# Filler matmuls on TensorE during the start of the norm and FFN phase, to keep the array clock up

A Trainium2 kernel in raw Bass, reviewed for correctness before it was run.

## The reference

~~~python
import numpy as np
import jax
import jax.numpy as jnp
def _softmax(x, axis=-1):
    return jax.nn.softmax(x, axis=axis)
def _gelu(x):
    return jax.nn.gelu(x, approximate=True)
def _silu(x):
    return jax.nn.silu(x)
def _sigmoid(x):
    return jax.nn.sigmoid(x)
def _layernorm(x, axis=-1, eps=1e-05):
    m = jnp.mean(x, axis=axis, keepdims=True)
    v = jnp.var(x, axis=axis, keepdims=True)
    return (x - m) / jnp.sqrt(v + eps)
def _scatter_add(tgt, idx, src, axis=0):
    return tgt.at[idx].add(src)
def _segment_sum(src, seg, n):
    return jax.ops.segment_sum(src, seg, n)
kernel_name = 'mk_prb_d1_jaxref_r8_d067e6'
def setup_inputs(seed: int=0):
    np.random.seed(seed)
    _w = jnp.asarray
    def _L0_attn_setup():
        import jax, jax.numpy as jnp
        import numpy as np
        N_HEADS = 16
        D_HEAD = 128
        D_MODEL = 256
        MAXLEN = 256
        key = jax.random.key(seed)
        ks = jax.random.split(key, 9)
        b, t = (2, 256)
        hd = N_HEADS * D_HEAD
        init = 0.02
        return {'x': jax.random.normal(ks[0], (b, t, D_MODEL), dtype=jnp.float32), 'Wq': jax.random.normal(ks[1], (D_MODEL, hd), dtype=jnp.float32) * init, 'bq': jnp.zeros((hd,), dtype=jnp.float32), 'Wk': jax.random.normal(ks[2], (D_MODEL, hd), dtype=jnp.float32) * init, 'bk': jnp.zeros((hd,), dtype=jnp.float32), 'Wv': jax.random.normal(ks[3], (D_MODEL, hd), dtype=jnp.float32) * init, 'bv': jnp.zeros((hd,), dtype=jnp.float32), 'Wo': jax.random.normal(ks[4], (hd, D_MODEL), dtype=jnp.float32) * init, 'bo': jnp.zeros((D_MODEL,), dtype=jnp.float32)}
    _L0_attn_in = _L0_attn_setup()
    def _L0_ffn_setup():
        import jax, jax.numpy as jnp
        import numpy as np
        BLOCK_SIZE = 32
        HIDDEN_SIZE = 256
        MLP_DIM = 2048
        NVFP4_LUT = jnp.array([0.0, 0.5, 1.0, 1.5, 2.0, 3.0, 4.0, 6.0, 0.0, -0.5, -1.0, -1.5, -2.0, -3.0, -4.0, -6.0], dtype=jnp.float32)
        def dequant_nvfp4(W_packed, scales, block=BLOCK_SIZE):
            N = W_packed.shape[0]
            low = W_packed & 15
            high = W_packed >> 4 & 15
            idx = jnp.stack([low, high], axis=-1).reshape(N, -1)
            vals = NVFP4_LUT[idx]
            K = vals.shape[1]
            vals = vals.reshape(N, K // block, block) * scales[:, :, None]
            return vals.reshape(N, K)
        key = jax.random.key(seed)
        ks = jax.random.split(key, 7)
        x = jax.random.normal(ks[0], (4, 32, HIDDEN_SIZE), dtype=jnp.float32)
        gate_W_packed = jax.random.randint(ks[1], (MLP_DIM, HIDDEN_SIZE // 2), 0, 32, dtype=jnp.int32)
        gate_scales = jax.random.uniform(ks[2], (MLP_DIM, HIDDEN_SIZE // BLOCK_SIZE), dtype=jnp.float32) * 0.1 + 0.001
        up_W_packed = jax.random.randint(ks[3], (MLP_DIM, HIDDEN_SIZE // 2), 0, 32, dtype=jnp.int32)
        up_scales = jax.random.uniform(ks[4], (MLP_DIM, HIDDEN_SIZE // BLOCK_SIZE), dtype=jnp.float32) * 0.1 + 0.001
        down_W_packed = jax.random.randint(ks[5], (HIDDEN_SIZE, MLP_DIM // 2), 0, 32, dtype=jnp.int32)
        down_scales = jax.random.uniform(ks[6], (HIDDEN_SIZE, MLP_DIM // BLOCK_SIZE), dtype=jnp.float32) * 0.1 + 0.001
        return {'x': x, 'gate_W_packed': gate_W_packed, 'gate_scales': gate_scales, 'up_W_packed': up_W_packed, 'up_scales': up_scales, 'down_W_packed': down_W_packed, 'down_scales': down_scales}
    _L0_ffn_in = _L0_ffn_setup()
    _d = {'L0_attn_x': _L0_attn_in['x'], 'L0_attn_Wq': _L0_attn_in['Wq'], 'L0_attn_bq': _L0_attn_in['bq'], 'L0_attn_Wk': _L0_attn_in['Wk'], 'L0_attn_bk': _L0_attn_in['bk'], 'L0_attn_Wv': _L0_attn_in['Wv'], 'L0_attn_bv': _L0_attn_in['bv'], 'L0_attn_Wo': _L0_attn_in['Wo'], 'L0_attn_bo': _L0_attn_in['bo'], 'L0_ffn_gate_W_packed': _L0_ffn_in['gate_W_packed'], 'L0_ffn_gate_scales': _L0_ffn_in['gate_scales'], 'L0_ffn_up_W_packed': _L0_ffn_in['up_W_packed'], 'L0_ffn_up_scales': _L0_ffn_in['up_scales'], 'L0_ffn_down_W_packed': _L0_ffn_in['down_W_packed'], 'L0_ffn_down_scales': _L0_ffn_in['down_scales']}
    _x0 = _d['L0_attn_x']
    _d['L0_attn_x'] = jax.random.normal(jax.random.fold_in(jax.random.key(seed), 1), (2, 1024, 256), dtype=_x0.dtype)
    del _x0
    return _d
def reference(L0_attn_x, L0_attn_Wq, L0_attn_bq, L0_attn_Wk, L0_attn_bk, L0_attn_Wv, L0_attn_bv, L0_attn_Wo, L0_attn_bo, L0_ffn_gate_W_packed, L0_ffn_gate_scales, L0_ffn_up_W_packed, L0_ffn_up_scales, L0_ffn_down_W_packed, L0_ffn_down_scales):
    def _L0_attn_ref(x, Wq, bq, Wk, bk, Wv, bv, Wo, bo):
        import jax, jax.numpy as jnp
        import numpy as np
        N_HEADS = 16
        D_HEAD = 128
        D_MODEL = 256
        MAXLEN = 256
        b, t, _ = x.shape
        h, dh = (N_HEADS, D_HEAD)
        scale = 1.0 / np.sqrt(dh).astype(np.float32)
        q = (x @ Wq + bq).reshape(b, h, t, dh)
        k = (x @ Wk + bk).reshape(b, t, h, dh).transpose(0, 2, 3, 1)
        v = (x @ Wv + bv).reshape(b, t, h, dh).transpose(0, 2, 1, 3)
        logits = jnp.einsum('bhtd,bhds->bhts', q, k) * scale
        mask = jnp.triu(jnp.full((t, t), -jnp.inf, dtype=x.dtype), k=1)
        weights = jax.nn.softmax(logits + mask, axis=-1)
        out = jnp.einsum('bhts,bhsd->bhtd', weights, v)
        out = out.transpose(0, 2, 1, 3).reshape(b, t, h * dh)
        return out @ Wo + bo
    def _L0_ffn_ref(x, gate_W_packed, gate_scales, up_W_packed, up_scales, down_W_packed, down_scales):
        import jax, jax.numpy as jnp
        import numpy as np
        BLOCK_SIZE = 32
        HIDDEN_SIZE = 256
        MLP_DIM = 2048
        NVFP4_LUT = jnp.array([0.0, 0.5, 1.0, 1.5, 2.0, 3.0, 4.0, 6.0, 0.0, -0.5, -1.0, -1.5, -2.0, -3.0, -4.0, -6.0], dtype=jnp.float32)
        def dequant_nvfp4(W_packed, scales, block=BLOCK_SIZE):
            N = W_packed.shape[0]
            low = W_packed & 15
            high = W_packed >> 4 & 15
            idx = jnp.stack([low, high], axis=-1).reshape(N, -1)
            vals = NVFP4_LUT[idx]
            K = vals.shape[1]
            vals = vals.reshape(N, K // block, block) * scales[:, :, None]
            return vals.reshape(N, K)
        B, S, H = x.shape
        xt = x.reshape(B * S, H)
        Wg = dequant_nvfp4(gate_W_packed, gate_scales)
        Wu = dequant_nvfp4(up_W_packed, up_scales)
        Wd = dequant_nvfp4(down_W_packed, down_scales)
        gate = jnp.einsum('th,nh->tn', xt, Wg)
        up = jnp.einsum('th,nh->tn', xt, Wu)
        gelu = jnp.tanh(0.7978845608028654 * (gate + 0.044715 * gate ** 3)) * gate * 0.5 + gate * 0.5
        inter = gelu * up
        out = jnp.einsum('tn,hn->th', inter, Wd)
        return out.reshape(B, S, H)
    x = L0_attn_x
    xn = _layernorm(x, axis=-1)
    x = x + _L0_attn_ref(xn, L0_attn_Wq, L0_attn_bq, L0_attn_Wk, L0_attn_bk, L0_attn_Wv, L0_attn_bv, L0_attn_Wo, L0_attn_bo) + _L0_ffn_ref(xn, L0_ffn_gate_W_packed, L0_ffn_gate_scales, L0_ffn_up_W_packed, L0_ffn_up_scales, L0_ffn_down_W_packed, L0_ffn_down_scales)
    return x
_drawn_inputs = setup_inputs
def setup_inputs(seed=0):
    import zlib
    import numpy as np
    out = dict(_drawn_inputs(seed))
    spreads = {'L0_attn_bq': (0.0, 0.8),
     'L0_attn_bk': (0.0, 0.8),
     'L0_attn_bv': (0.0, 0.8),
     'L0_attn_bo': (0.0, 0.8)}
    factors = {'L0_attn_Wq': 8.0, 'L0_attn_Wk': 8.0, 'L0_attn_Wv': 8.0, 'L0_attn_Wo': 8.0}
    for name, (base, spread) in spreads.items():
        noise = np.random.default_rng([zlib.crc32(name.encode()), seed]).standard_normal(out[name].shape)
        drawn = base * np.exp(spread * noise) if base else spread * noise
        out[name] = jnp.asarray(drawn.astype(out[name].dtype))
    for name, factor in factors.items():
        out[name] = (out[name] * factor).astype(out[name].dtype)
    return out
~~~

## The kernel before

This version passed the check below.

Parts that the change does not touch are left out, as marked.

~~~python
from contextlib import ExitStack
import numpy as np
import concourse.bass as bass
from concourse import mybir
F32, F32R = mybir.dt.float32, mybir.dt.float32r
BF16, I32 = mybir.dt.bfloat16, mybir.dt.int32
ACT = mybir.ActivationFunctionType
ALU = mybir.AluOpType
AX = mybir.AxisListType
P = 128
BATCH, SEQ, DM = 2, 1024, 256
TOK = BATCH * SEQ
HEADS, DH = 16, 128
FF = 2048
QBLOCK = 32
KC = DM // P
NT = TOK // P
N = 512
EPS = 1e-5
SCALE = float(np.float32(1.0) / np.sqrt(np.float32(DH)))
GELU_A, GELU_B = 0.7978845608028654, 0.044715
LOADS = 4
WQ_AHEAD = 3
MASKED = -3.0e38
def flat(ap):
    return ap.rearrange("p a b -> p (a b)")
def split_matmul(nc, out, w_hi, w_lo, m_hi, m_lo, start, stop):
    nc.tensor.matmul(out, w_hi, m_hi, start=start, stop=False)
    nc.tensor.matmul(out, w_hi, m_lo, start=False, stop=False)
    return nc.tensor.matmul(out, w_lo, m_hi, start=False, stop=stop)
def wait(eng, sem, count):
    if isinstance(count, int) and count <= 0:
# ... lines 33 to 49 left out
def norm_and_ffn(nc, sh, d):
    NJ = FF // P
    TC = TOK // N
    BODY = 4 * TC
    GROUPS = BODY // 2
    W6 = 6 * P
    ps, acc, ident = sh["ps"], sh["acc"], sh["ident"]
    xn_hi, xn_lo = sh["xn_hi"], sh["xn_lo"]
    G = [ps[:, i, :] for i in (0, 1)]
    U = [ps[:, i, :] for i in (2, 3)]
    D = ps[:, 4:6, :]
    WT = ps[:, 6:8, :]
    with ExitStack() as c:
        sb = lambda name, shape, dt: c.enter_context(nc.sbuf_tensor(name, shape, dt))
        sem = lambda name: c.enter_context(nc.semaphore(name))
# ... lines 65 to 150 left out
        def _(pool):
# ... lines 152 to 157 left out
            nc.gpsimd.affine_select(out=ident[:], in_=ident[:], compare_op=ALU.not_equal, fill=1.0, base=0,
                                    pattern=[[-1, P]], channel_multiplier=1).then_inc(made, 1)
            for dst, value in ((sh["ident_b"], 0.0), (sh["mask_b"], 0.0), (sh["minus_one"], -1.0)):
                nc.gpsimd.memset(dst[:], value).then_inc(sh["masks_zeroed"], 1)
            pool.wait_ge(sh["masks_zeroed"], 3)
            for dst, op, fill in ((sh["ident_b"], ALU.not_equal, 1.0), (sh["mask_b"], ALU.is_ge, MASKED)):
                nc.gpsimd.affine_select(out=dst[:], in_=dst[:], compare_op=op, fill=fill, base=0,
                                        pattern=[[-1, P]], channel_multiplier=1).then_inc(sh["masks_made"], 1)
            def piece(j, part):
                if part == 0:
# ... lines 168 to 216 left out
            kv_low(nc, pool, sh, 1)
        @block.scalar
        def _(act):
            load_x(act, 0)
            load_raw(act, 1, 1)
            load_x(act, 2)
            def linear(j, parts):
                for part in parts:
                    if part == 0:
                        act.wait_ge(ints_done, j + 1)
                    wait(act, vals_done, j * 3 - (2, 2, 1, 0)[part])
                    if part == 0:
                        ins = nc.scalar.activation(over4[:], mag[:], ACT.Relu, bias=offsets[:, 0:1])
                    elif part == 1:
                        ins = nc.scalar.activation(over6[:], mag[:], ACT.Relu, bias=offsets[:, 1:2], scale=2.0)
                    elif part == 2:
                        ins = nc.scalar.activation(mag_f[:], mag[:], ACT.Copy)
                    else:
                        ins = nc.scalar.activation(half_sign[:], sgn[:], ACT.Identity, bias=offsets[:, 2:3],
                                                   scale=-0.125)
                    ins.then_inc(linear_done, 1)
            def weights_high(j, slot, downs):
                act.wait_ge(wt_done, j + 1)
                wait(act, down_done, downs)
                nc.scalar.activation(w_hi[:, slot, :, :].rearrange("p a b -> p (a b)"), flat(WT)[:, 0:W6],
                                     ACT.Copy).then_inc(wt_hi_done, 1)
            act.wait_ge(offsets_set, 4)
            linear(0, range(4))
            def xn_high(g):
                for b in (2 * g, 2 * g + 1):
                    act.wait_ge(xt_done, b + 1)
                    nc.scalar.activation(xn_hi[:, b % KC, g * N:(g + 1) * N], ps[:, xt_bank(b), :], ACT.Copy
                                         ).then_inc(xt_hi_done, 1)
            xn_high(0)
            xn_high(1)
            linear(1, range(4))
            weights_high(0, 0, 0)
            linear(2, (0, 1))
            weights_high(1, 1, 0)
            xn_high(2)
            linear(2, (2, 3))
            def hid_high(it, kk):
                act.wait_ge(hid_done, it * BODY + (kk + 1))
                wait(act, down_done, it * GROUPS + (kk // 2 - 1))
                nc.scalar.activation(hid_hi[:, kk % 4, :], hid[:, kk % 4, :], ACT.Copy
                                     ).then_inc(hid_hi_done, 1)
            def body(it, first):
                for kk in range(BODY):
                    k1 = it * BODY + (kk + 1)
                    act.wait_ge(gu_done, k1)
                    nc.scalar.activation(sq[:, kk % 2, :], G[kk % 2], ACT.Square, scale=float(np.sqrt(GELU_B))
                                         ).then_inc(sq_done, 1)
                    if not (first and kk == 0):
                        hid_high(it, kk - 1)
                    m = kk // 4
                    linear(it * 4 + (3 + m), ((), (0, 1), (2,), (3,))[kk % 4])
                    act.wait_ge(inner_done, k1)
                    nc.scalar.activation(th[:, kk % 2, :], inner[:, kk % 2, :], ACT.Tanh, scale=GELU_A
                                         ).then_inc(th_done, 1)
                    if first and kk == 0:
                        xn_high(3)
                    if kk % 4 == 3:
                        weights_high(it * 4 + (2 + m), (2 + m) % 4, it * GROUPS + TC * (m // 2))
            body(0, True)
            with act.Fori(1, NJ // 4) as it:
                body(it, False)
            hid_high(NJ // 4 - 1, BODY - 1)
            kv_high(nc, act, sh, 32)
        @block.vector
        def _(dve):
            def integers(j, slot):
                dve.wait_ge(raw_in[slot], (j >> 1) * 48 + 48)
                wait(dve, linear_done, j * 4)
                for dst, mask in ((mag, 7), (sgn, 8)):
                    pairs = dst[:].rearrange("p (k two) -> p k two", two=2)
                    nc.vector.tensor_scalar(pairs[:, :, 0], raw[:, slot, :], mask, None, ALU.bitwise_and)
                    last = nc.vector.tensor_scalar(pairs[:, :, 1], raw[:, slot, :], 4, mask,
                                                   ALU.logical_shift_right, ALU.bitwise_and)
                last.then_inc(ints_done, 1)
            def weights_low(j, slot):
                dve.wait_ge(wt_hi_done, j + 1)
                nc.vector.tensor_tensor(w_lo[:, slot, :, :].rearrange("p a b -> p (a b)"), flat(WT)[:, 0:W6],
                                        w_hi[:, slot, :, :].rearrange("p a b -> p (a b)").bitcast(F32),
                                        ALU.subtract).then_inc(wt_lo_done, 1)
            def statistics(g):
                tiles = range(4 * g, 4 * g + 4)
                dve.wait_ge(x_in[g], 16)
                for t in tiles:
                    nc.vector.bn_stats(stats[:, t, :], x_all[:, t, :]).then_inc(stats_done, 1)
                for t in tiles:
                    dve.wait_ge(stats_done, t + 1)
                    nc.vector.bn_aggr(mean_var[:, t, :], stats[:, t, :]).then_inc(mean_done, 1)
                dve.wait_ge(mean_done, 4 * g + 4)
                nc.vector.tensor_scalar(var_eps[:, 4 * g:4 * g + 4], mean_var[:, 4 * g:4 * g + 4, 1], EPS, None,
                                        ALU.add).then_inc(eps_done, 1)
            def rows(g):
                dve.wait_ge(rstd_done, g + 1)
                wait(dve, xt_done, KC * (g - 1))
                for t in range(4 * g, 4 * g + 4):
                    nc.vector.tensor_scalar(xn_rows[:, g % 2, t % 4, :], x_all[:, t, :], mean_var[:, t, 0:1],
                                            rstd[:, t:t + 1], ALU.subtract, ALU.mult).then_inc(rows_done, 1)
            def xn_low(g):
                for b in (2 * g, 2 * g + 1):
                    ch = b % KC
                    dve.wait_ge(xt_hi_done, b + 1)
                    nc.vector.tensor_tensor(xn_lo[:, ch, g * N:(g + 1) * N], ps[:, xt_bank(b), :],
                                            xn_hi[:, ch, g * N:(g + 1) * N].bitcast(F32), ALU.subtract
                                            ).then_inc(xt_lo_done, 1)
            statistics(0)
            integers(0, 0)
            statistics(1)
            rows(0)
            rows(1)
            integers(1, 1)
            xn_low(0)
            xn_low(1)
            statistics(2)
            weights_low(0, 0)
            rows(2)
            integers(2, 0)
            statistics(3)
            rows(3)
            weights_low(1, 1)
            xn_low(2)
            dve.wait_ge(bo_in, 16)
            def add_down(tc, count, fresh):
                dve.wait_ge(down_done, count)
                cols = slice(tc * N, (tc + 1) * N)
                if fresh:
                    for h in range(KC):
                        last = nc.vector.tensor_scalar(acc[:, h, cols], D[:, h, :], bo_col[:, h:h + 1], None,
                                                       ALU.add)
                else:
                    last = nc.vector.tensor_tensor(acc[:, :, cols], D, acc[:, :, cols], ALU.add)
                last.then_inc(acc_done, 1)
            def body(it, first):
                for kk in range(BODY):
                    s, k1 = kk % 2, it * BODY + (kk + 1)
                    dve.wait_ge(sq_done, k1)
                    nc.vector.scalar_tensor_tensor(inner[:, s, :], sq[:, s, :], 1.0, G[s], ALU.add, ALU.mult
                                                   ).then_inc(inner_done, 1)
                    if kk % 2 == 1 and not (first and kk == 1):
                        add_down((kk - 3) // 2 % TC, it * GROUPS + (kk - 1) // 2, first and kk < 2 * TC + 3)
                    if kk % 4 == 0:
                        integers(it * 4 + (3 + kk // 4), (3 + kk // 4) % 2)
                    dve.wait_ge(th_done, k1)
                    nc.vector.scalar_tensor_tensor(gated[:, s, :], th[:, s, :], 1.0, G[s], ALU.add, ALU.mult
                                                   ).then_inc(gated_done, 1)
                    dve.wait_ge(gated_done, k1)
                    wait(dve, hid_lo_done, it * BODY + (kk - 3))
                    nc.vector.scalar_tensor_tensor(hid[:, kk % 4, :], gated[:, s, :], 0.5, U[s], ALU.mult,
                                                   ALU.mult).then_inc(hid_done, 1)
                    if first and kk == 0:
                        xn_low(3)
                    if kk % 4 == 3:
                        weights_low(it * 4 + (2 + kk // 4), (2 + kk // 4) % 4)
            body(0, True)
            with dve.Fori(1, NJ // 4) as it:
                body(it, False)
            add_down(TC - 1, NJ // 4 * GROUPS, False)
        @block.tensor
        def _(pe):
            pe.wait_ge(made, 1)
            def transpose_xn(g):
                pe.wait_ge(rows_done, 4 * g + 4)
                wait(pe, xt_lo_done, KC * (g - 2) if g < 3 else KC * g)
                for b in (2 * g, 2 * g + 1):
                    for t in range(4):
                        ch = b % KC
                        last = nc.tensor.transpose(ps[:, xt_bank(b), t * P:(t + 1) * P],
                                                   xn_rows[:, g % 2, t, ch * P:(ch + 1) * P], ident[:])
                    last.then_inc(xt_done, 1)
            def transpose_weights(j):
                pe.wait_ge(w_rows_done, j + 1)
                wait(pe, wt_lo_done, j)
                for b in range(6):
                    last = nc.tensor.transpose(WT[:, b // 4, b % 4 * P:(b % 4 + 1) * P],
                                               w_rows[:, b * P:(b + 1) * P], ident[:])
                last.then_inc(wt_done, 1)
            def gate_up(kk, k, slot, new_chunk):
                s, cols = kk % 2, slice(kk // 2 % TC * N, (kk // 2 % TC + 1) * N)
                if new_chunk is not None:
                    pe.wait_ge(wt_lo_done, new_chunk + 1)
                wait(pe, hid_done, k - 1)
                for bank, first_block in ((G[s], 0), (U[s], 2)):
                    for ch in range(KC):
                        last = split_matmul(nc, bank, w_hi[:, slot, first_block + ch, :],
                                            w_lo[:, slot, first_block + ch, :], xn_hi[:, ch, cols],
                                            xn_lo[:, ch, cols], ch == 0, ch == KC - 1)
                last.then_inc(gu_done, 1)
            def down(kk, k, slot):
                pe.wait_ge(hid_lo_done, k + 1)
                if kk % 2 == 0:
                    wait(pe, acc_done, k // 2 if isinstance(k, int) else k >> 1)
                for h in range(KC):
                    last = split_matmul(nc, D[:, h, :], w_hi[:, slot, 4 + h, :], w_lo[:, slot, 4 + h, :],
                                        hid_hi[:, kk % 4, :], hid_lo[:, kk % 4, :], kk % 2 == 0, kk % 2 == 1)
                if kk % 2 == 1:
                    last.then_inc(down_done, 1)
            slot_of = lambda kk: kk // (2 * TC) % 2 * 2 + kk % 2
            transpose_xn(0)
            transpose_xn(1)
            transpose_weights(0)
            pe.wait_ge(xt_lo_done, 2 * KC)
            def body(it, first):
                for kk in range(BODY):
                    k = it * BODY + kk
                    fresh = kk // 2 % TC == 0
                    gate_up(kk, k, slot_of(kk), it * 4 + slot_of(kk) if fresh else None)
                    if first and kk == 0:
                        transpose_weights(1)
                        transpose_xn(2)
                    if first and kk == 1:
                        transpose_xn(3)
                    if first and kk == 2:
                        pe.wait_ge(xt_lo_done, 4 * KC)
                    if not (first and kk < 2):
                        down((kk - 2) % BODY, it * BODY + (kk - 2), slot_of((kk - 2) % BODY))
                    if kk % 4 == 2:
                        transpose_weights(it * 4 + (2 + kk // 4))
            body(0, True)
            with pe.Fori(1, NJ // 4) as it:
                body(it, False)
            for kk in (BODY - 2, BODY - 1):
                down(kk, (NJ // 4 - 1) * BODY + kk, slot_of(kk))
def attention(nc, sh, d, out):
    GROUP = N // (SEQ // HEADS)
    GROUPS = BATCH * HEADS // GROUP
    PAIRS = GROUP // 2
    TILES = SEQ // P
    CHUNKS = 12
    QT = N // P
    QUARTER = 2 * P
    SPLITS = 2 * GROUP + 1
    LAG = 3
    ps, acc, ident = sh["ps"], sh["acc"], sh["ident"]
    xn_hi, xn_lo = sh["xn_hi"], sh["xn_lo"]
    S = [ps[:, 0:2, :], ps[:, 2:4, :]]
    O, M = ps[:, 4, :], ps[:, 5, :]
    T = [ps[:, 6, :], ps[:, 7, :]]
    with ExitStack() as c:
        sb = lambda name, shape, dt: c.enter_context(nc.sbuf_tensor(name, shape, dt))
        sem = lambda name: c.enter_context(nc.semaphore(name))
        ident_b, mask_b, minus_one = sh["ident_b"], sh["mask_b"], sh["minus_one"]
        bk_now, bv_now = sb("bk_now", [P, 2], F32), sb("bv_now", [P, 2], F32)
        bq, bk, bv, wq_in, kv_hi, kv_lo = (sh[name] for name in ("bq", "bk", "bv", "wq_in", "kv_hi", "kv_lo"))
        wo_in = sb("wo_in", [P, DM], F32)
        wo_hi, wo_lo = sb("wo_hi", [P, 2, DM], F32R), sb("wo_lo", [P, 2, DM], F32R)
        wq_hi, wq_lo = sb("wq_hi", [P, LOADS, KC, DH], F32R), sb("wq_lo", [P, LOADS, KC, DH], F32R)
        q_all = sb("q_all", [P, GROUP, SEQ // HEADS, HEADS], F32)
        q_hi, q_lo = sb("q_hi", [P, 2, N], F32R), sb("q_lo", [P, 2, N], F32R)
        k_hi, k_lo = sb("k_hi", [P, 2, SEQ], F32R), sb("k_lo", [P, 2, SEQ], F32R)
        v_hi, v_lo = (sb(name, [P, 2, TILES, DH], F32R) for name in ("v_hi", "v_lo"))
        v_t = sb("v_t", [P, 2, N], F32)
        probs = sb("probs", [P, 4, SEQ], F32)
        neg_max, row_sum, inv_sum = (sb(name, [P, 2 * TILES], F32) for name in ("neg_max", "row_sum", "inv_sum"))
        pt_hi, pt_lo = (sb(name, [P, 2, TILES, QUARTER], F32R) for name in ("pt_hi", "pt_lo"))
        o_hi, o_lo = sb("o_hi", [P, N], F32R), sb("o_lo", [P, N], F32R)
        wo_loaded = sem("wo_loaded")
        bias_in, kv_loaded, wq_loaded, kv_lo_done = (
            sh[name] for name in ("bias_in", "kv_loaded", "wq_loaded", "kv_lo_done"))
        bias_set = sem("bias_set")
        wq_hi_done, wq_lo_done, qp_done, q_done = (sem(s) for s in ("wq_hi_done", "wq_lo_done", "qp_done", "q_done"))
        wo_hi_done, wo_lo_done = sem("wo_hi_done"), sem("wo_lo_done")
        q_hi_done, q_lo_done = sem("q_hi_done"), sem("q_lo_done")
        scores_done, max_done, exp_done, inv_done, probs_done = (
            sem(s) for s in ("scores_done", "max_done", "exp_done", "inv_done", "probs_done"))
        pt_done, pt_hi_done, pt_lo_done = sem("pt_done"), sem("pt_hi_done"), sem("pt_lo_done")
        pv_done, o_hi_done, o_lo_done = sem("pv_done"), sem("o_hi_done"), sem("o_lo_done")
        job_done, job_hi_done, job_lo_done = sem("job_done"), sem("job_hi_done"), sem("job_lo_done")
        x_res_in, out_t_done, out_added, out_stored = (
            sem(s) for s in ("x_res_in", "out_t_done", "out_added", "out_stored"))
        x_res = q_all[:, 0:NT * DM // SEQ].rearrange("p a r c -> p (a r c)")
        RES = 2 * DM
        ALL = BATCH * HEADS * TILES
        block = c.enter_context(nc.Block())
        JOBS = ["K0", "K1", "V0", "O0a", "O0b", "V1", "Vt0", "O1a", "O1b", "Vt1"]
        ON_SCALAR = ["K0", "K1", "V0", "V1", "Vt0", "Vt1"]
        ON_VECTOR = ["K0", "K1", "O0a", "O0b", "Vt0", "O1a", "O1b", "Vt1"]
        FIRST_AT = {0: "K0", 2: "O0a", 6: "O1b", 7: "Vt1"}
        EARLY_AT = {1: "K1", 3: "O0b", 5: "O1a"}
        LATE_AT = {1: "V0", 3: "V1", 4: "Vt0"}
        EAGER = (1, 3, 7)
        FIRST_JOBS = ON_SCALAR
        OUTPUTS = ["O0a", "O0b", "O1a", "O1b"]
        chunk_of = lambda i: i if i < QT else 2 * i - QT
        banks_of = lambda i: 1 if i < QT else 2
        class Pair:
            def __init__(self, o, p):
                self.o, self.p = o, p
                self.first = isinstance(p, int) and p == 0
            def count(self, k, c):
                if self.first and c <= 0:
                    return 0
                return self.o * (GROUP * k) + self.p * (2 * k) + c
            def head(self, par):
                return self.o * GROUP + self.p * 2 + par
            def shift(self, par, job):
                if not (self.first and par == 0):
                    return 0
                return sum(other[0] == "O" for other in JOBS[JOBS.index(job) + 1:])
            def jobs(self, par, job):
                return self.count(len(JOBS), par * len(JOBS) + len(ON_SCALAR) - len(OUTPUTS) + JOBS.index(job) + 1
                                  + self.shift(par, job))
            def hi(self, par, job):
                return self.count(len(ON_SCALAR), (par + 1) * len(ON_SCALAR) + ON_SCALAR.index(job) + 1)
            def lo(self, par, job, before=0):
                return self.count(len(ON_VECTOR), par * len(ON_VECTOR) + 4 - len(OUTPUTS) + ON_VECTOR.index(job) + 1
                                  + self.shift(par, job) - before)
        class Drain(Pair):
            def __init__(self):
                self.o, self.p, self.first = GROUPS - 1, PAIRS, False
            def jobs(self, par, job):
                return self.count(len(JOBS), len(ON_SCALAR) - len(OUTPUTS) + OUTPUTS.index(job) + 1)
            def lo(self, par, job, before=0):
                return self.count(len(ON_VECTOR), 4 - len(OUTPUTS) + OUTPUTS.index(job) + 1 - before)
        def lagging(b, t, lag):
            return None if b.first and t < lag else divmod(t - lag, TILES)
        def loops(eng, group_start, pair, drain):
            group_start(0)
            pair(Pair(0, 0))
            with eng.Fori(1, PAIRS) as p:
                pair(Pair(0, p))
            with eng.Fori(1, GROUPS) as o:
                group_start(o)
                with eng.Fori(0, PAIRS) as p:
                    pair(Pair(o, p))
            drain(Drain())
        def q_loop(eng, body):
            for u in range(4):
                body(0, u)
            with eng.Fori(1, HEADS // 4) as four:
                for u in range(4):
                    body(four * 4, u)
        def acc_cols(head, half):
            return bass.ds(((head >> 4) & (BATCH - 1)) * SEQ + half * N, N)
        @block.sync
        def _(sp):
            sp.wait_ge(q_lo_done, GROUPS * SPLITS)
            sp.dma_start(x_res.rearrange("p (t k) -> p t k", k=DM), d["x"].rearrange("(t p) k -> p t k", p=P)
                         ).then_inc(x_res_in, 16)
            for g in range(NT // 2):
                sp.wait_ge(out_added, g + 1)
                sp.dma_start(out.rearrange("(t p) k -> p t k", p=P)[:, 2 * g:2 * g + 2, :],
                             x_res[:, g * RES:(g + 1) * RES].rearrange("p (t k) -> p t k", k=DM)
                             ).then_inc(out_stored, 16)
            sp.wait_ge(out_stored, 16 * (NT // 2))
        @block.scalar
        def _(act):
            def load_wo(head):
                act.dma_start(wo_in[:], d["wo"][bass.ds((head & (HEADS - 1)) * DH, DH), :]).then_inc(wo_loaded, 16)
            def wo_high(n16, slot):
                act.wait_ge(wo_loaded, n16)
                nc.scalar.activation(wo_hi[:, slot, :], wo_in[:], ACT.Copy).then_inc(wo_hi_done, 1)
            def set_bias(now, bias, head, par):
                nc.scalar.activation(now[:, par:par + 1], bias[:, bass.ds(head & (HEADS - 1), 1)], ACT.Copy
                                     ).then_inc(bias_set, 1)
            act.wait_ge(bias_in, 48)
            set_bias(bk_now, bk, 0, 0)
            set_bias(bk_now, bk, 1, 1)
            act.wait_ge(bias_set, 2)
            def evacuate(job, jobs, par):
                act.wait_ge(job_done, jobs)
                half = int(job[-1])
                if job[0] == "K":
                    ins = nc.scalar.activation(k_hi[:, par, half * N:(half + 1) * N], M, ACT.Identity,
                                               bias=bk_now[:, par:par + 1])
                elif job in ("V0", "V1"):
                    ins = nc.scalar.activation(v_t[:, half, :], M, ACT.Copy)
                else:
                    ins = nc.scalar.activation(flat(v_hi[:, par, half * QT:(half + 1) * QT, :]), M, ACT.Copy)
                ins.then_inc(job_hi_done, 1)
            def q_split(m, half):
                rows = q_all[:, bass.ds(m, 1), half * 32:half * 32 + 32, :].rearrange("p a r c -> p (a r c)")
                nc.scalar.activation(q_hi[:, half, :], rows, ACT.Copy).then_inc(q_hi_done, 1)
            def wq_high(before, slot, loads, block_):
                act.wait_ge(wq_loaded[slot], loads)
                wait(act, qp_done, before + (1 - LOADS))
                nc.scalar.activation(flat(wq_hi[:, slot, :, :]), flat(wq_in[:, slot, :, :]), ACT.Copy
                                     ).then_inc(wq_hi_done, 1)
                wait(act, wq_lo_done, before)
                load_wq(act, sh, d, block_ + WQ_AHEAD, (slot + WQ_AHEAD) % LOADS)
            def group_start(o):
                if isinstance(o, int):
                    for n in range(WQ_AHEAD):
                        wq_high(n, n, 16, n)
                    evacuate("K0", 1, 0)
                    act.wait_ge(kv_lo_done, 1)
                    load_kv(act, sh, d, 1)
                    load_wo(0)
                def wq_block(before, u):
                    rounds = 1 + (u + WQ_AHEAD) // LOADS
                    wq_high(o * HEADS + (before + (u + WQ_AHEAD)), (u + WQ_AHEAD) % LOADS,
                            (o * HEADS + before) * (16 // LOADS) + 16 * rounds, before + (u + WQ_AHEAD))
                    if isinstance(o, int) and isinstance(before, int):
                        evacuate(FIRST_JOBS[u + 1], u + 2, 0)
                        if FIRST_JOBS[u + 1] == "V1":
                            kv_high(nc, act, sh, 64)
                q_loop(act, wq_block)
                if isinstance(o, int):
                    evacuate("Vt1", 6, 0)
                act.wait_ge(q_done, o * HEADS + HEADS)
                q_split(0, 0)
            def pt_high(b, par, i):
                for ch in range(banks_of(i)):
                    at = chunk_of(i) + ch
                    blocks = min(QT, i + 1 - ch * QT)
                    act.wait_ge(pt_done, b.count(CHUNKS, par * CHUNKS + at + 1))
                    nc.scalar.activation(
                        pt_hi[:, i // 2 % 2, ch * QT:ch * QT + blocks, i % 2 * P:(i % 2 + 1) * P],
                        T[at % 2][:, 0:blocks * P].rearrange("p (a b) -> p a b", b=P), ACT.Copy
                    ).then_inc(pt_hi_done, 1)
            def o_high(b, par, half):
                act.wait_ge(pv_done, b.count(4, par * 4 + 2 * half + 2))
                nc.scalar.activation(o_hi[:], O, ACT.Identity, bias=bv_now[:, par % 2:par % 2 + 1]
# ... lines 632 to 718 left out
        def _(dve):
# ... lines 720 to 776 left out
            def pair(b):
                for t in range(2 * TILES):
# ... lines 779 to 803 left out
                    nc.vector.tensor_reduce(neg_max[:, t:t + 1], flat(S[t % 2])[:, 0:(i + 1) * P], AX.X, ALU.max,
                                            negate=True).then_inc(max_done, 1)
                    if not hurry:
                        take_out(EARLY_AT.get(i))
            def add_residual(g):
# ... lines 809 to 811 left out
                cols = x_res[:, g * RES:(g + 1) * RES]
                nc.vector.tensor_tensor(cols, ps[:, g % 4, :], cols, ALU.add).then_inc(out_added, 1)
            def drain(b):
                def output(job):
# ... lines 816 to 836 left out
            loops(dve, group_start, pair, drain)
        @block.tensor
        def _(pe):
            pe.wait_ge(sh["masks_made"], 2)
            def project(job, head, weights):
                cols = bass.ds(((head >> 4) & (BATCH - 1)) * SEQ + int(job[1]) * N, N)
# ... lines 843 to 848 left out
            def v_rows(half):
                for t in range(QT):
                    last = nc.tensor.transpose(M[:, t * P:(t + 1) * P], v_t[:, half, t * P:(t + 1) * P], ident[:])
                return last
            def first_job(n):
# ... lines 854 to 879 left out
            def scores(b, t):
# ... lines 881 to 889 left out
                for bank in range(i // QT + 1):
# ... lines 891 to 893 left out
                    last = split_matmul(nc, S[t % 2][:, bank, 0:width], q_hi[:, half, cols], q_lo[:, half, cols],
                                        k_hi[:, par, keys], k_lo[:, par, keys], True, not diagonal)
                    if diagonal:
                        last = nc.tensor.matmul(S[t % 2][:, bank, cols], ident_b[:], mask_b[:], start=False, stop=True)
                last.then_inc(scores_done, 1)
            def transposes(b, par, i, slot):
                pe.wait_ge(probs_done, b.count(TILES, par * TILES + i + 1))
                for ch in range(banks_of(i)):
                    at = chunk_of(i) + ch
                    wait(pe, pt_lo_done, b.count(CHUNKS, par * CHUNKS + at - 1))
                    for n in range(min(QT, i + 1 - ch * QT)):
                        s = ch * QT + n
                        last = nc.tensor.transpose(T[at % 2][:, n * P:(n + 1) * P], probs[:, slot, s * P:(s + 1) * P],
                                                   ident[:])
                    last.then_inc(pt_done, 1)
# ... lines 909 to 918 left out
            def output(b, par, half, h):
                pe.wait_ge(o_lo_done, b.count(2, par * 2 + half + 1))
                cols = slice(h * P, (h + 1) * P)
                slot = par % 2
                return split_matmul(nc, M, wo_hi[:, slot, cols], wo_lo[:, slot, cols], o_hi[:], o_lo[:], True, True)
            def job(b, par, name):
                if name is None or (b.first and par == 0 and name in OUTPUTS):
# ... lines 926 to 955 left out
            def to_rows(g):
# ... lines 957 to 960 left out
                for t in range(2):
                    for h in range(KC):
                        last = nc.tensor.transpose(ps[:, g % 4, (2 * t + h) * P:(2 * t + h + 1) * P],
                                                   acc[:, h, (2 * g + t) * P:(2 * g + t + 1) * P], ident[:])
                last.then_inc(out_t_done, 1)
# ... lines 966 to 986 left out
def layer(nc, d, out):
    with ExitStack() as c:
        sb = lambda name, shape, dt: c.enter_context(nc.sbuf_tensor(name, shape, dt))
        sh = {
            "xn_hi": sb("xn_hi", [P, KC, TOK], F32R), "xn_lo": sb("xn_lo", [P, KC, TOK], F32R),
            "acc": sb("acc", [P, KC, TOK], F32), "ident": sb("ident", [P, P], F32),
            "ps": c.enter_context(nc.psum_tensor("ps", [P, 8, N], F32)),
        }
        sem = lambda name: c.enter_context(nc.semaphore(name))
        for name, shape, dt in (("kv_in", [P, KC, 2 * DH], F32), ("kv_hi", [P, KC, 2 * DH], F32R),
                                ("kv_lo", [P, KC, 2 * DH], F32R), ("wq_in", [P, LOADS, KC, DH], F32),
                                ("ident_b", [P, P], BF16), ("mask_b", [P, P], BF16), ("minus_one", [P, 1], F32),
                                ("bq", [P, HEADS], F32), ("bk", [P, HEADS], F32), ("bv", [P, HEADS], F32)):
            sh[name] = sb(name, shape, dt)
        for name in ("kv_loaded", "kv_hi_done", "kv_lo_done", "bias_in", "masks_zeroed", "masks_made"):
            sh[name] = sem(name)
        sh["wq_loaded"] = [sem(f"wq_loaded{s}") for s in range(LOADS)]
        norm_and_ffn(nc, sh, d)
        attention(nc, sh, d, out)
def kernel(**inputs):
# ... lines 1007 to 1018 left out
    for short, (name, shape) in names.items():
# ... lines 1020 to 1025 left out
        d[short] = nc.dram_tensor(f"in_{short}", a.shape, mybir.dt.from_np(a.dtype), kind="ExternalInput").ap()
    out = nc.dram_tensor("out", (TOK, DM), F32, kind="ExternalOutput").ap()
# ... lines 1028 to 1031 left out
~~~

## The change

While the first activations and weights are being prepared, TensorE has long gaps and its clock falls back to the half rate. The change adds `idle(products)`, which issues small bf16 identity products between the first transposes and inside the first two trips of the FFN body. The results go to the last 128 columns of PSUM bank 7, which the transposed weights leave unused, and nobody reads them. A wait on `masks_made` ensures that `ident_b` exists before the first product.

~~~diff
--- before.py
+++ after.py
@@ -413,22 +413,31 @@
                                         hid_hi[:, kk % 4, :], hid_lo[:, kk % 4, :], kk % 2 == 0, kk % 2 == 1)
                 if kk % 2 == 1:
                     last.then_inc(down_done, 1)
             slot_of = lambda kk: kk // (2 * TC) % 2 * 2 + kk % 2
+            def idle(products):
+                for _ in range(products):
+                    nc.tensor.matmul(ps[:, 7, N - P:N], sh["ident_b"][:], sh["ident_b"][:], start=True, stop=True)
+            pe.wait_ge(sh["masks_made"], 1)
+            idle(64)
             transpose_xn(0)
+            idle(32)
             transpose_xn(1)
             transpose_weights(0)
+            idle(28)
             pe.wait_ge(xt_lo_done, 2 * KC)
             def body(it, first):
                 for kk in range(BODY):
                     k = it * BODY + kk
                     fresh = kk // 2 % TC == 0
                     gate_up(kk, k, slot_of(kk), it * 4 + slot_of(kk) if fresh else None)
                     if first and kk == 0:
+                        idle(36)
                         transpose_weights(1)
                         transpose_xn(2)
                     if first and kk == 1:
                         transpose_xn(3)
+                        idle(24)
                     if first and kk == 2:
                         pe.wait_ge(xt_lo_done, 4 * KC)
                     if not (first and kk < 2):
                         down((kk - 2) % BODY, it * BODY + (kk - 2), slot_of((kk - 2) % BODY))
~~~

## The check

The check is the build for the chip, then a run in the instruction-level simulator with its race detector on. The run must end, and the outputs must be finite and agree with the reference within bounds. The ways it can end:

A. it passes
B. a data race: two accesses to the same memory (SBUF, PSUM or DRAM) that nothing orders, a PSUM bank conflict among them
C. a semaphore race: a wait that different increments can meet, or an increment or clear that is not ordered with a wait and can change what the wait sees
D. deadlock or hang: instructions wait on each other for ever, whether the build finds the cycle, the simulator stops, or the run times out
E. NaN or inf turns up in an output or on the way
F. wrong values: finite, but they differ from the reference by more than the check allows
G. a read of memory that was never written or still holds another tile's data, or an access out of bounds
H. the build refuses the kernel: no space, an operand or instruction that the hardware rules do not allow, or a check of the builder such as low-precision accumulation
I. the chip stops the program with an error

## The review, before the run

**Operands of the filler.** `ident_b` is zeroed by Pool, which waits on `masks_zeroed` for 3, then runs `affine_select` and increments `masks_made`. `ident_b` is first in that loop and Pool does both increments, so `pe.wait_ge(sh["masks_made"], 1)` covers the right write. The later wait for 2 in attention is unaffected. A bf16 128×128 by 128×128 product into 128 fp32 columns is legal and fits one bank. Nothing visible makes Pool wait on PE before this point, so no cycle appears.

**Destination bytes.** `idle` writes `ps[:, 7, N - P:N]`, bank 7 columns 384 to 511. `WT = ps[:, 6:8, :]` is read only as `flat(WT)[:, 0:W6]` with W6 = 768, and `transpose_weights` writes the same columns, which are all of bank 6 and columns 0 to 255 of bank 7. The bytes are disjoint. `start=True` clears the written-bits of all of bank 7 but leaves the data. The weight blocks there are plain transposes, so no open sum is damaged. Attention writes its `T` banks before reading them.

**Destination bank.** Disjoint bytes are not enough. The Trainium skill's PSUM page says that two engines on one bank and quadrant at once collide even at disjoint columns, TensorE write against ScalarE or VectorE read included. All 128 partitions are involved, so every quadrant is shared. Each call must therefore be ordered against the two readers of bank 7, `weights_high` on ACT and `weights_low` on DVE.

- `idle(64)` and `idle(32)` come before `transpose_weights(0)`. ACT cannot read WT before `wt_done` reaches 1. `xt_bank` is not shown, but `transpose_weights(0)` follows `transpose_xn(1)` without waiting for its readers, so blocks 0 to 3 cannot lie in banks 6 or 7. Safe.
- `idle(36)` follows `gate_up` at kk = 0, which waits `wt_lo_done` >= 1. Both reads of chunk 0 are over and chunk 1 is not yet transposed. Safe.
- `idle(24)` follows `gate_up` at kk = 1, where `slot_of(1)` = 1 and the wait is `wt_lo_done` >= 2. Chunk 1 has been read and chunk 2 is transposed only at kk = 2. Safe.
- `idle(28)` directly follows `transpose_weights(0)`, whose last transpose raises `wt_done` to 1. That releases `act.wait_ge(wt_done, j + 1)` in `weights_high(0, 0, 0)`, which reads bank 7. `weights_low(0, 0)` then reads bank 7 after `wt_hi_done`. PE takes no wait between that increment and the 28 products. The next PE wait is `xt_lo_done` for 4, after them, and it does not cover the weights. The first PE wait on `wt_lo_done` is inside `gate_up`. Nothing orders these writes against either read.

**Does it overlap in time?** A 128-column product takes about 56 ns warm and 107 ns cold, so 28 take about 1.6 to 3 µs. The ACT copy of 768 columns takes nearly 1 µs and the DVE subtraction follows. ACT has `linear(1, range(4))` ahead of it, which needs `vals_done` up to 3. That count belongs to chunk 0, whose rows `transpose_weights(0)` itself waits for. ACT is therefore likely to be ready near `wt_done`, and the filler occupies just the interval in which bank 7 is read.

The old kernel kept this rule for WT: `wait(pe, wt_lo_done, j)` precedes every overwrite of WT, and `weights_low` waits on `wt_hi_done`.

**Other checks.** No semaphore gains or loses an increment. Loop counts are unchanged, since `idle` runs only before the loop or under `first`. Values are untouched, because no reader in this phase takes columns 384 to 511, and attention writes its `T` banks before reading them.

The least trusted place is `idle(28)`. The remaining doubt is whether the detector works by bank or only by bytes.

Chances: A 17%, B 76%, C 2%, D 1%, E 1%, F 1%, G 1%, H 1%, I 0%.

Forecast: B

## The result

The version failed with a data race.

~~~text
PsumBankConflict: PSUM bank conflict (core 0): Activation READ(ps) and the earlier PE WRITE(ps) both use PSUM bank 7, partitions 0-31, and nothing orders them: the earlier instruction is PE instruction #140 and engine Activation is only synchronized with PE instructions through #118. Two engines may not access one 2048-byte PSUM bank within the same 32-partition quadrant at the same time, reads included and whether or not their bytes overlap (here partitions 0-127 on PE and 0-127 on Activation): the bank is one single-ported RAM per partition and the hardware does not arbitrate. On trn2 the NEFF runs to completion and NRT reports TRAINIUM_NC_ERROR_TYPE_PSUM_COLLISION (NRT_EXEC_COMPLETED_WITH_ERR, code 1004), a colliding read can return corrupted data and a colliding Activation or DVE write is mostly dropped; measured for every pairing of a PE write, an Activation read or write and a DVE read or write in one block, clean across quadrants and across banks. Order the two with a semaphore wait, or put them on different banks. (neuron-cc's scheduler fences such pairs, in a pass concourse does not run; Tile serializes the accesses to each PSUM bank.)
Prior Instruction I-1710 :  PE Matmult out=[dt.float32@ps_set+3968:[[4096, 128], [1, 128]]] in=[dt.bfloat16@ident_b_set:[[128, 128], [1, 128]], dt.bfloat16@ident_b_set:[[128, 128], [1, 128]]] start_tensor_calc=True stop_tensor_calc=True tile_size=(128, 128) tile_position=(0, 0) 
Current Instruction I-586 : ACT Activation wait:S[wt_done]>=1 out=[dt.float32r@w_hi_set:[[3072, 128], [1, 768]]] in=[dt.float32@ps_set+3072:[[4096, 128], [1, 768]], 0, 1, 0] func=ActivationFunctionType.Copy  update:S[wt_hi_done]++1
~~~

## The repair

A later version passed the same check. Against the failing version:

~~~diff
--- before.py
+++ after.py
@@ -408,41 +408,40 @@
                 pe.wait_ge(hid_lo_done, k + 1)
                 if kk % 2 == 0:
                     wait(pe, acc_done, k // 2 if isinstance(k, int) else k >> 1)
                 for h in range(KC):
                     last = split_matmul(nc, D[:, h, :], w_hi[:, slot, 4 + h, :], w_lo[:, slot, 4 + h, :],
                                         hid_hi[:, kk % 4, :], hid_lo[:, kk % 4, :], kk % 2 == 0, kk % 2 == 1)
                 if kk % 2 == 1:
                     last.then_inc(down_done, 1)
             slot_of = lambda kk: kk // (2 * TC) % 2 * 2 + kk % 2
-            def idle(products):
+            def idle(products, bank):
                 for _ in range(products):
-                    nc.tensor.matmul(ps[:, 7, N - P:N], sh["ident_b"][:], sh["ident_b"][:], start=True, stop=True)
+                    nc.tensor.matmul(ps[:, bank, 0:P], sh["ident_b"][:], sh["ident_b"][:], start=True, stop=True)
             pe.wait_ge(sh["masks_made"], 1)
-            idle(64)
+            idle(64, 5)
             transpose_xn(0)
-            idle(32)
+            idle(32, 5)
             transpose_xn(1)
             transpose_weights(0)
-            idle(28)
+            idle(28, 5)
             pe.wait_ge(xt_lo_done, 2 * KC)
             def body(it, first):
                 for kk in range(BODY):
                     k = it * BODY + kk
                     fresh = kk // 2 % TC == 0
                     gate_up(kk, k, slot_of(kk), it * 4 + slot_of(kk) if fresh else None)
                     if first and kk == 0:
-                        idle(36)
+                        idle(36, 5)
                         transpose_weights(1)
                         transpose_xn(2)
                     if first and kk == 1:
                         transpose_xn(3)
-                        idle(24)
                     if first and kk == 2:
                         pe.wait_ge(xt_lo_done, 4 * KC)
                     if not (first and kk < 2):
                         down((kk - 2) % BODY, it * BODY + (kk - 2), slot_of((kk - 2) % BODY))
                     if kk % 4 == 2:
                         transpose_weights(it * 4 + (2 + kk // 4))
             body(0, True)
             with pe.Fori(1, NJ // 4) as it:
                 body(it, False)
~~~

## Which parts matter

Each of these was run through the same check:

- only the part of the repair at lines 439 to 439 (from `idle(24)`) of the failing version: failed with a data race, as before

## Why

The fault is the call `idle(28)` that directly follows `transpose_weights(0)`. Its products write `ps[:, 7, N - P:N]`, that is bank 7, columns 384 to 511. The last transpose of `transpose_weights(0)` raises `wt_done` to 1, and that count releases the first reader of bank 7, `weights_high(0, 0, 0)` on ScalarE, through `act.wait_ge(wt_done, j + 1)`. PE goes straight on into the 28 products. Its next wait, `pe.wait_ge(xt_lo_done, 2 * KC)`, stands after them, and ScalarE waits for nothing that PE raises later than `wt_done`.

The message fits this by count. Up to and including `transpose_weights(0)`, PE issues 64 + 8 + 32 + 8 + 6 = 118 products and transposes. ScalarE is "only synchronized with PE instructions through #118", which is the transpose that raises `wt_done`. The 28 products are then #119 to #146, and the reported #140 is the 22nd of them. This count takes one instruction per product or transpose and none for the waits.

The addresses agree as well. The write at `ps_set+3968` is 7 × 512 + 384. The read at `ps_set+3072` with 768 columns is all of bank 6 and columns 0 to 255 of bank 7. No byte is shared. The conflict is over the bank, on all 128 partitions.

`weights_low(0, 0)` on VectorE reads the same bank after `wt_hi_done`. By the code it is equally unordered against the 28 products, but no run reported it.

In the repair, `idle` takes a bank, and every remaining call passes 5. For this fault the line that counts is `idle(28, 5)`, together with the new signature and the output `ps[:, bank, 0:P]`. The filler then leaves the banks of `WT` altogether, so the readers of chunk 0 no longer meet PE in bank 7. This is a real cure: the two engines are on different banks, which the message itself offers as one of the two remedies.

Bank 5 belongs to `D`. The first `down` runs at kk = 2 of the first body, after all the filler on the same engine, and each sum in `D` begins with `start` true. Whatever the filler left is therefore overwritten before `add_down` reads it.

The other moved calls did not need the move on this account. `idle(64)` and `idle(32)` run before WT is first filled. `idle(36)` follows `gate_up` at kk = 0, which waits for `wt_lo_done` of 1.

Removing `idle(24)` is not the cure. Run alone, it failed with a data race as before. In bank 7 that call was ordered against the readers of `WT`, because `gate_up` at kk = 1 waits for `wt_lo_done` of 2 and chunk 2 is transposed only at kk = 2.

Whether `idle(24)` could have been kept and moved to bank 5 is not settled. It follows `transpose_xn(3)`, and the banks of those blocks come from `xt_bank`, whose definition is among the omitted lines. Moving only `idle(28)` to bank 5 should be enough if the blocks of `transpose_xn(3)` are not in bank 7 (not run). A wait on `wt_lo_done` of 1 before `idle(28)` would also order the pair, but the filler would then start later (not run).

## On a chip

Yes: by the Trainium skill's page "PSUM — Partial Sum Buffer", a TensorE write and a ScalarE read that meet in one bank and quadrant raise a collision error even at disjoint columns, the run ends with status 1004, and the read mostly returns wrong data, here high halves of those blocks of the first weight chunk that lie in bank 7. The code leaves the two unordered, so the harm comes whenever their accesses to bank 7 overlap in time; no run on a chip is shown.

## The review in hindsight

The review was right on the letter and on the line. The step that decided it was "Disjoint bytes are not enough", which turned the question from columns into banks. It then took each call in turn and asked which PE wait stands between `wt_done` and the filler. For `idle(28)` it found "PE takes no wait between that increment and the 28 products", and it named `weights_high(0, 0, 0)` as the first reader, which is the instruction in the message.

Its clearing of `idle(24)` is not contradicted by the later run: taking that call out left the race in place, though that run does not test whether the call was ordered.

The doubt it kept, "whether the detector works by bank or only by bytes", is answered by the message, which speaks of the bank "whether or not their bytes overlap".

It could have gone one step further by counting 64 + 8 + 32 + 8 + 6 = 118, which fixes exactly the last PE instruction that `wt_done` covers.

## What to carry to other kernels

When scratch writes are put into the unused columns of a PSUM bank, treat the whole bank within each 32-partition quadrant as the shared thing, because disjoint columns do not make a TensorE write safe beside a read by another engine. For each inserted instruction, look at the increments before it in its engine's stream whose consumers no wait of that engine between the increment and the inserted instruction covers: whoever those increments release may run beside the new instruction. Check every call site separately, since the same helper can be ordered at four places and unordered at the fifth.
